# A change to a kernel

A Trainium2 kernel in raw Bass. Each change is traced through the code before it is run; then its result is given, and at the end why.

## The inputs

From the reference program:

~~~python
kernel_name = 'mk_adj_resnorm_d1_adj_r2_10415c'
_drawn_inputs = setup_inputs
def setup_inputs(seed: int=0):
    np.random.seed(seed)
    _w = jnp.asarray
    def _rec_inputs():
        import jax
        import jax.numpy as jnp
        _gk = jax.random.key(seed)
        x = -0.0002928 + 1 * jax.random.normal(jax.random.fold_in(_gk, 1), (32, 256, 256), jnp.float32)
        _a = jax.random.bernoulli(jax.random.fold_in(_gk, 2), 0.03125, (32, 256, 256))
        _a = jnp.logical_or(_a, jnp.swapaxes(_a, -1, -2))
        _a = jnp.logical_or(_a, jnp.eye(256, dtype=bool))
        adj = _a.astype(jnp.int32)
        return (x, adj)
    x, adj = _rec_inputs()
    def _L0_gnn_setup():
        import jax, jax.numpy as jnp
        import numpy as np
        L = 3
        D = 256
        B, N = (8, 512)
        EPS = 1e-05
        def layernorm(x, gamma, beta):
            mu = jnp.mean(x, axis=-1, keepdims=True)
            var = jnp.var(x, axis=-1, keepdims=True)
            return (x - mu) * jax.lax.rsqrt(var + EPS) * gamma + beta
        key = jax.random.key(seed)
        ks = jax.random.split(key, 12)
        s = 1.0 / np.sqrt(D)
        node_features = jax.random.normal(ks[0], (B, N, D), dtype=jnp.float32)
        adjacency_matrix = jax.random.randint(ks[1], (B, N, N), 0, 2, dtype=jnp.int32)
        return {'node_features': node_features, 'adjacency_matrix': adjacency_matrix, 'attn_w': jax.random.normal(ks[2], (L, 2 * D), dtype=jnp.float32) * (1.0 / np.sqrt(2 * D)), 'attn_b': jax.random.normal(ks[3], (L,), dtype=jnp.float32) * 0.01, 'W1': jax.random.normal(ks[4], (L, D, 4 * D), dtype=jnp.float32) * s, 'b1': jnp.zeros((L, 4 * D), dtype=jnp.float32), 'W2': jax.random.normal(ks[5], (L, 4 * D, D), dtype=jnp.float32) * (1.0 / np.sqrt(4 * D)), 'b2': jnp.zeros((L, D), dtype=jnp.float32), 'g1': jnp.ones((L, D), dtype=jnp.float32), 'beta1': jnp.zeros((L, D), dtype=jnp.float32), 'g2': jnp.ones((L, D), dtype=jnp.float32), 'beta2': jnp.zeros((L, D), dtype=jnp.float32)}
    _L0_gnn_all = _L0_gnn_setup()
    _L0_gnn_in = {k: v for k, v in _L0_gnn_all.items() if k in ('attn_w', 'attn_b', 'W1', 'b1', 'W2', 'b2', 'g1', 'beta1', 'g2', 'beta2')}
    del _L0_gnn_all
    return {'x': x, 'adj': adj, 'L0_gnn_attn_w': _L0_gnn_in['attn_w'], 'L0_gnn_attn_b': _L0_gnn_in['attn_b'], 'L0_gnn_W1': _L0_gnn_in['W1'], 'L0_gnn_b1': _L0_gnn_in['b1'], 'L0_gnn_W2': _L0_gnn_in['W2'], 'L0_gnn_b2': _L0_gnn_in['b2'], 'L0_gnn_g1': _L0_gnn_in['g1'], 'L0_gnn_beta1': _L0_gnn_in['beta1'], 'L0_gnn_g2': _L0_gnn_in['g2'], 'L0_gnn_beta2': _L0_gnn_in['beta2']}
def setup_inputs(seed=0):
    import zlib
    import numpy as np
    out = dict(_drawn_inputs(seed))
    spreads = {'L0_gnn_b1': (0.0, 0.1),
     'L0_gnn_b2': (0.0, 0.1),
     'L0_gnn_g1': (1.0, 0.2),
     'L0_gnn_beta1': (0.0, 0.1),
     'L0_gnn_g2': (1.0, 0.2),
     'L0_gnn_beta2': (0.0, 0.1)}
    factors = {'L0_gnn_attn_b': 64.0}
    for name, (base, spread) in spreads.items():
        noise = np.random.default_rng([zlib.crc32(name.encode()), seed]).standard_normal(out[name].shape)
        drawn = base * np.exp(spread * noise) if base else spread * noise
        out[name] = jnp.asarray(drawn.astype(out[name].dtype))
    for name, factor in factors.items():
        out[name] = (out[name] * factor).astype(out[name].dtype)
    return out
~~~

## The kernel

This version passes the check below. Parts that the changes do not touch are left out, as marked.

~~~python
from contextlib import ExitStack, nullcontext
import concourse.bass as bass
from concourse import mybir
F32 = mybir.dt.float32
BF16 = mybir.dt.bfloat16
F16 = mybir.dt.float16
I32 = mybir.dt.int32
U8 = mybir.dt.uint8
ALU = mybir.AluOpType
ACT = mybir.ActivationFunctionType
P = 128
EPS = 1e-5
# ... lines 13 to 15 left out
class Unit:
    def __init__(self, pair, c):
        self.pair, self.c = pair, c
        self.par = c % 2
        self.half = pair + c // 2
        self.n = 2 * pair + c
    def plus(self, k):
        return Unit(self.pair, self.c + k)
def not_first(w):
    return not (isinstance(w.n, int) and w.n == 0)
def runs(keys, cuts):
    a = 0
    for b in range(1, len(keys) + 1):
        if b == len(keys) or keys[b] != keys[a] or b in cuts:
# ... lines 30 to 33 left out
def gnn_kernel(nc, x, adj, attn_w, attn_b, W1, b1, W2, b2, g1, beta1, g2, beta2, out):
    B, N, D = x.shape
    L, _, F = W1.shape
    R = N // P
    G = 2
    T = G * R
    TOK = T * P
    KD = D // P
    FC = F // P
    PL = B // G
    U = L * PL
    PAIRS = U // 2
    TD = T * D
    NB1 = 3
    def layer(u):
        return u // PL if 0 <= u < U else None
    x_d = x.rearrange("(u g) (r q) d -> u q g r d", g=G, q=P)
    out_d = out.rearrange("(u g) (r q) d -> u q g r d", g=G, q=P)
    adj_d = adj.rearrange("(u g) (r q) j -> u q g r j", g=G, q=P)
    MASK_BYTES = P * T * N * 2
    mask_store = nc.dram_tensor("mask_store", [PL * MASK_BYTES], U8, kind="Internal").ap()
    with ExitStack() as ctx:
# ... lines 56 to 59 left out
        def sem(name):
            return ctx.enter_context(nc.semaphore(name))
        x_store = sb("x_store", [P, PL * TD], F32)
        w_stage = [x_store[:, l * KD * F:(l + 1) * KD * F] for l in range(2 * L)]
        w1_stage = [w_stage[2 * l].rearrange("p (k f) -> p k f", k=KD) for l in range(L)]
        w2_stage = [w_stage[2 * l + 1].rearrange("p (c d) -> p c d", c=FC) for l in range(L)]
        w1_hi = sb("w1_hi", [P, L, KD, F], BF16)
        w1_lo = sb("w1_lo", [P, L, KD, F], BF16)
        w2_hi = sb("w2_hi", [P, L, FC, D], BF16)
        w2_lo = sb("w2_lo", [P, L, FC, D], BF16)
        g1_col = sb("g1_col", [P, L, KD], F32)
        beta1_col = sb("beta1_col", [P, L, KD], F32)
        b1_col = sb("b1_col", [P, L, FC], F32)
        g1_row = sb("g1_row", [P, L, D], F32)
        shift1_row = sb("shift1_row", [P, L, D], F32)
        g2_row = sb("g2_row", [P, L, D], F32)
        beta2_row = sb("beta2_row", [P, L, D], F32)
        attn_row = sb("attn_row", [P, L, 2 * D], F32)
        attn_b_row = sb("attn_b_row", [P, L], F32)
        ident = sb("ident", [P, P], F32)
        neg_eye = sb("neg_eye", [P, R, N], F32)
        eps_c = sb("eps_c", [P, T], F32)
        mhalf_c = sb("mhalf_c", [P, T], F32)
# ... lines 83 to 89 stand in the diff
        e1 = sb("e1", [P, T, N], F32)
        e2 = sb("e2", [P, T, N], F32)
        pt_hi = sb("pt_hi", [P, G, R, N], F16)
        pt_lo = sb("pt_lo", [P, G, R, N], F16)
        x_hi = sb("x_hi", [P, T, D], BF16)
        x_lo = sb("x_lo", [P, T, D], BF16)
        nrm = [sb(f"nrm{i}", [P, T, D], F32) for i in range(2)]
        nt_hi = [sb(f"nt_hi{i}", [P, KD, TOK], F16) for i in range(2)]
        nt_lo = [sb(f"nt_lo{i}", [P, KD, TOK], F16) for i in range(2)]
# ... lines 99 to 101 left out
        zb = sb("zb", [P, T, D], F32)
        b2_row = zb[:, 0:L, :]
# ... lines 104 to 117 left out
        nmr = sb("nmr", [P, T], F32)
        s_bank = psum("s_bank", [P, G, N], F32)
        xb = psum("xb", [P, 2 * 512], F32)
        f1_bank = [psum(f"f1_bank{i}", [P, TOK], F32) for i in range(NB1)]
        f2_bank = psum("f2_bank", [P, T, D], F32)
        xb_pt = xb[:].rearrange("p (g c i) -> p g c i", g=G, c=R)
        xb_agg = xb[:].rearrange("p (t d) -> p t d", t=T)
        xb_nt = xb[:].rearrange("p (k n) -> p k n", k=KD)
        s_x = [sem(f"s_x{i}") for i in range(2)]
        s_adj = [sem(f"s_adj{i}") for i in range(2)]
# ... lines 128 to 135 stand in the diff
        s_w = [sem(f"s_w{i}") for i in range(2 * L)]
        s_const = sem("s_const")
        s_ident = sem("s_ident")
        s_whi = sem("s_whi")
        s_wlo = sem("s_wlo")
        s_b1ps = sem("s_b1ps")
        s_b1 = sem("s_b1")
        s_shift = sem("s_shift")
# ... lines 144 to 156 left out
        s_xhi = sem("s_xhi")
        s_xlo = sem("s_xlo")
# ... lines 159 to 169 left out
        s_gelu = sem("s_gelu")
# ... lines 171 to 176 left out
        s_n2 = sem("s_n2")
        s_xa1 = sem("s_xa1")
        s_xa = sem("s_xa")
        s_fin = sem("s_fin")
        s_nmr = sem("s_nmr")
        s_norm3 = sem("s_norm3")
        FIN0 = (L - 1) * PL
        CUTS = (1, FIN0 // 2 + 1, FIN0 // 2 + 2)
        def stored_mask(at):
            return mask_store[bass.ds(at, MASK_BYTES)].rearrange("(q b) -> q b", q=P)
        def mask_bytes(w):
            return mask[w.par][:].rearrange("q t d -> q (t d)").bitcast(U8)
        block = ctx.enter_context(nc.Block())
        @block.sync
        def _(sp):
            def load_x(w, l, p):
                if l == 0:
                    src = x_d[p]
                else:
                    sp.wait_ge(s_xstore[w.par], 16 * (w.half - PL // 2 + 1))
                    src = x_store[:, bass.ts(p, TD)].rearrange("q (t d) -> q t d", t=T)
                dst = x_in[w.par][:].rearrange("q (g r) d -> q g r d", g=G) if l == 0 else x_in[w.par][:]
                sp.dma_start(dst, src).then_inc(s_x[w.par], 16)
            def load_adj(w, p):
                dst = adj_in[w.par].rearrange("q (g r) d -> q g r d", g=G)
                sp.dma_start(dst, adj_d[p]).then_inc(s_adj[w.par], 16)
            def load_mask(w, l, at):
                if l == 1:
                    sp.wait_ge(s_mstore[w.par], 16 * (PL // 2))
                sp.wait_ge(s_smax, w.n - 1)
# ... lines 207 to 212 stand in the diff
            row(attn_b_row[:], attn_b.partition_broadcast(P), s_attn_p)
            load_adj(u0, 0)
            load_x(u0.plus(1), 0, 1)
            load_adj(u0.plus(1), 1)
            with nc.allow_non_contiguous_dma(reason="a few parameters, feature on the partition"):
# ... lines 218 to 239 stand in the diff
            def step(u, key):
                l_prev, l_x, l_next, l_fin = key
                last = L - 1
                places = {}
                for k, l in ((-1, l_prev), (-2, l_fin), (3, l_x), (4, l_next)):
                    if l is not None:
                        v = u.n + k - PL * l
                        if k == 4 and l > 0:
                            v = v * MASK_BYTES
                        places[k, l] = v if isinstance(v, int) else sp.snap(v)
                def at(k, l):
# ... lines 251 to 260 stand in the diff
                    sp.dma_start(x_store[:, bass.ts(at(-1, l_prev), TD)].rearrange("q (t d) -> q t d", t=T),
                                 zb[:]).then_inc(s_xstore[v.par], 16)
# ... lines 263 to 270 stand in the diff
                    load_x(v, l_x, at(3, l_x))
                if l_next == 0:
                    v = u.plus(4)
                    sp.wait_ge(s_conv, v.n - 1)
                    load_adj(v, at(4, 0))
                elif l_next is not None:
# ... lines 277 to 286 stand in the diff
                pe.wait_ge(s_dots, 2 * T * (w.n + 1))
                pe.wait_ge(s_smax, w.n)
                for t in range(T):
                    mm = pe.transpose(s_bank[:, t // R, (t % R) * P:(t % R + 1) * P],
                                      dots[:, 1, t:t + 1].to_broadcast([P, P]), ident[:])
                mm.then_inc(s_sj, 1)
            def p_transposes(w):
                pe.wait_ge(s_p, T * (w.n + 1))
                pe.wait_ge(s_ntlo, w.n)
                for t in range(T):
                    for c in range(R):
                        mm = pe.transpose(xb_pt[:, t // R, c, (t % R) * P:(t % R + 1) * P],
                                          e1[:, t, c * P:(c + 1) * P], ident[:])
                mm.then_inc(s_pt, 1)
            def aggregate(w):
                pe.wait_ge(s_ptlo, w.n + 1)
                pe.wait_ge(s_xlo, w.n + 1)
                for t in range(T):
                    g, r = t // R, t % R
                    parts = [(a, b, c) for c in range(R) for a, b in ((pt_hi, x_hi), (pt_hi, x_lo), (pt_lo, x_hi))]
                    for i, (a, b, c) in enumerate(parts):
                        mm = pe.matmul(xb_agg[:, t, :], a[:, g, c, r * P:(r + 1) * P], b[:, g * R + c, :],
                                       start=(i == 0), stop=(i == len(parts) - 1))
                    if r == R - 1:
                        mm.then_inc(s_agg, 1)
            def n_transposes(w):
                pe.wait_ge(s_n1, w.n + 1)
                for k in range(KD):
                    for t in range(T):
                        mm = pe.transpose(xb_nt[:, k, t * P:(t + 1) * P],
                                          nrm[w.par][:, t, k * P:(k + 1) * P], ident[:])
                mm.then_inc(s_nt, 1)
            def hidden(u, l, c):
                if c == 0:
                    pe.wait_ge(s_ntlo, u.n + 1)
                pe.wait_ge(s_gelu, FC * u.n + max(0, c - NB1 + 1))
                parts = [(a, b, k) for k in range(KD) for a, b in ((w1_hi, nt_hi), (w1_hi, nt_lo), (w1_lo, nt_hi))]
                for i, (a, b, k) in enumerate(parts):
                    mm = pe.matmul(f1_bank[c % NB1][:], a[:, l, k, c * P:(c + 1) * P], b[u.par][:, k, :],
                                   start=(i == 0), stop=(i == len(parts) - 1))
                mm.then_inc(s_f1, 1)
            def project(u, l, c):
                pe.wait_ge(s_glo, FC * u.n + c + 1)
                if c == 0:
                    pe.wait_ge(s_z, u.n)
                for t in range(T):
                    for i, (a, b) in enumerate(((g_hi, w2_hi), (g_hi, w2_lo), (g_lo, w2_hi))):
                        mm = pe.matmul(f2_bank[:, t, :], a[c % 3][:, t * P:(t + 1) * P], b[:, l, c, :],
                                       start=(c == 0 and i == 0 and t % 2 == 0), stop=(c == FC - 1 and i == 2),
                                       skip_group_check=True)
                mm.then_inc(s_f2, 1)
            pe.wait_ge(s_ident, 1)
            scores(Unit(0, 0))
# ... lines 340 to 363 stand in the diff
                project(u, l, 1)
                if mid:
                    aggregate(u.plus(1))
                hidden(u, l, 4)
                project(u, l, 2)
                hidden(u, l, 5)
                project(u, l, 3)
                hidden(u, l, 6)
                project(u, l, 4)
                hidden(u, l, 7)
                if mid:
                    n_transposes(u.plus(1))
                project(u, l, 5)
                if front:
# ... lines 378 to 386 stand in the diff
        @block.scalar
        def _(act):
            def exps(w):
                act.wait_ge(s_bias, w.n + 1)
                act.wait_ge(s_pt, w.n)
                for t in range(T):
                    act.activation(e1[:, t, :], ty[:, t, :], ACT.Exp, bias=bias1[:, t:t + 1]).then_inc(s_exp, 1)
                    act.activation(e2[:, t, :], ty[:, t, :], ACT.Exp, bias=bias2[:, t:t + 1],
                                   scale=SLOPE).then_inc(s_exp, 1)
            def p_high(w):
                act.wait_ge(s_pt, w.n + 1)
                act.wait_ge(s_agg, G * w.n)
                act.activation(pt_hi[:].rearrange("p g c i -> p (g c i)"), xb[:], ACT.Identity).then_inc(s_pthi, 1)
            def x_high(w):
                act.wait_ge(s_x[w.par], 16 * (w.half + 1))
                act.wait_ge(s_agg, G * w.n)
                act.activation(x_hi[:], x_in[w.par][:], ACT.Identity).then_inc(s_xhi, 1)
            def n_high(w):
                act.wait_ge(s_nt, w.n + 1)
                act.activation(nt_hi[w.par][:].rearrange("p k n -> p (k n)"), xb[:], ACT.Identity)\
                   .then_inc(s_nthi, 1)
            def gelu(u, l, c):
                act.wait_ge(s_f1, FC * u.n + c + 1)
                act.wait_ge(s_glo, FC * u.n + max(0, c - 1))
                act.activation(g_f[c % 2][:], f1_bank[c % NB1][:], ACT.Gelu, bias=b1_col[:, l, c:c + 1])\
                   .then_inc(s_gelu, 1)
            def g_high(u, c):
                act.wait_ge(s_gelu, FC * u.n + c + 1)
                act.wait_ge(s_f2, FC * u.n + max(0, c - 2))
                act.activation(g_hi[c % 3][:], g_f[c % 2][:], ACT.Identity).then_inc(s_ghi, 1)
            def store_mask(w):
                act.wait_ge(s_conv, w.n + 1)
                act.dma_start(stored_mask(w.n * MASK_BYTES), mask_bytes(w)).then_inc(s_mstore[w.par], 16)
# ... lines 420 to 452 stand in the diff
                    p_high(u.plus(1))
                for c in (1, 2):
                    gelu(u, l, c)
                    g_high(u, c)
                if exp_:
                    exps(u.plus(2))
                for c in range(3, FC):
                    gelu(u, l, c)
                    g_high(u, c)
                    if c == 4:
                        if exp_:
# ... lines 464 to 477 stand in the diff
            for k in (-2, -1):
                final_norm(Unit(PAIRS, k))
        @block.vector
        def _(dve):
            def node_dots(w, l, which=(1, 0)):
                if 1 in which:
                    dve.wait_ge(s_x[w.par], 16 * (w.half + 1))
                    dve.wait_ge(s_sj, w.n)
                    dve.wait_ge(s_bias, w.n)
                for s in which:
                    for t in range(T):
                        i = (1 - s) * T + t
                        dve.wait_ge(s_dots, 2 * T * w.n + max(0, i - 1))
                        dve.scalar_tensor_tensor(junk[t % 2][:], x_in[w.par][:, t, :], 1.0,
                                                     attn_row[:, l, s * D:(s + 1) * D], ALU.mult, ALU.mult,
                                                     accum_out=dots[:, s, t:t + 1]).then_inc(s_dots, 1)
            def make_mask(w):
                dve.wait_ge(s_adj[w.par], 16 * (w.half + 1))
                if not_first(w):
                    dve.wait_ge(s_smax, w.n - 1)
                dve.wait_ge(s_mstore[w.par], 16 * w.half)
                eye = neg_eye[:].rearrange("p r n -> p (r n)")
                for g in range(G):
                    v = dve.tensor_tensor(mask[w.par][:, g * R:(g + 1) * R, :].rearrange("p r n -> p (r n)"),
                                          adj_in[w.par][:, g * R:(g + 1) * R, :].rearrange("p r n -> p (r n)"),
# ... lines 503 to 505 left out
                m = mask[w.par][:].rearrange("p t n -> p (t n)")
                dve.tensor_scalar(m, m, MASKED, None, ALU.mult).then_inc(s_conv, 1)
            def row_max(w, l):
# ... lines 509 to 511 left out
                else:
                    dve.wait_ge(s_mask[w.par], 16 * (w.half - PL // 2 + 1))
                dve.wait_ge(s_dots, 2 * T * (w.n + 1))
                dve.wait_ge(s_exp, 2 * T * w.n)
                dve.tensor_scalar(cb[:], dots[:, 0, :], attn_b_row[:, l:l + 1], None, ALU.add).then_inc(s_bstep, 1)
                for t in range(T):
                    v = dve.tensor_tensor_reduce(ty[:, t, :], s_bank[:, t // R, :], mask[w.par][:, t, :], 1.0,
                                                 LEAST, ALU.add, ALU.max, smax[:, t:t + 1])
# ... lines 520 to 522 left out
                dve.tensor_tensor(zm[:], smax[:], cb[:], ALU.add).then_inc(s_bstep, 1)
                dve.wait_ge(s_bstep, 3 * w.n + 2)
                dve.scalar_tensor_tensor(rmax[:], zm[:], SLOPE, zm[:], ALU.mult, ALU.max).then_inc(s_bstep, 1)
                dve.wait_ge(s_bstep, 3 * w.n + 3)
                dve.tensor_tensor(bias1[:], cb[:], rmax[:], ALU.subtract)
                dve.scalar_tensor_tensor(bias2[:], cb[:], SLOPE, rmax[:], ALU.mult, ALU.subtract).then_inc(s_bias, 1)
            def combine(w):
                for t in range(T):
                    dve.wait_ge(s_exp, 2 * T * w.n + 2 * t + 2)
                    dve.scalar_tensor_tensor(e1[:, t, :], e1[:, t, :], 1.0, e2[:, t, :], ALU.mult, ALU.max,
                                             accum_out=den[:, t:t + 1]).then_inc(s_p, 1)
                dve.wait_ge(s_p, T * (w.n + 1))
                dve.reciprocal(rden[w.par][:], den[:]).then_inc(s_rden, 1)
            def p_low(w):
# ... lines 537 to 545 stand in the diff
                dve.wait_ge(s_rden, w.n + 1)
                for t in range(T):
                    if t % R == 0:
                        dve.wait_ge(s_agg, G * w.n + t // R + 1)
                    dve.scalar_tensor_tensor(nrm[w.par][:, t, :], xb_agg[:, t, :], rden[w.par][:, t:t + 1],
                                             x_in[w.par][:, t, :],
                                             ALU.mult, ALU.add).then_inc(s_y, 1)
            def bn_halves(i, src, k, ready, per):
                dve.wait_ge(s_mv[i], k)
                for t in range(T):
                    dve.wait_ge(ready, per * k + (t + 1 if per > 1 else 1))
                    dve.bn_stats(bs[i][:, t, :], src[:, t, :]).then_inc(s_bn[i], 1)
            def mean_variance(i, k):
                dve.wait_ge((s_n1, s_n2, s_nmr)[i], k)
                dve.wait_ge(s_bn[i], T * (k + 1))
                dve.memset(marker[:], 0.0)
                for t in range(T):
                    v = dve.bn_aggr(mv[i][:, t, :], bs[i][:, t, :])
                v.then_inc(s_mv[i], 1)
            def normalise1(w):
                dve.wait_ge(s_rs[0], w.n + 1)
                for t in range(T):
                    v = dve.tensor_scalar(nrm[w.par][:, t, :], nrm[w.par][:, t, :], mv[0][:, t, 0:1], rs[0][:, t:t + 1],
                                          ALU.subtract, ALU.mult)
                v.then_inc(s_n1, 1)
            def n_low(w):
                dve.wait_ge(s_nthi, w.n + 1)
                dve.tensor_tensor(nt_lo[w.par][:].rearrange("p k n -> p (k n)"), xb[:],
                                  nt_hi[w.par][:].rearrange("p k n -> p (k n)"), ALU.subtract).then_inc(s_ntlo, 1)
            def gl(u, c):
                dve.wait_ge(s_ghi, FC * u.n + c + 1)
                dve.tensor_tensor(g_lo[c % 3][:], g_f[c % 2][:], g_hi[c % 3][:], ALU.subtract).then_inc(s_glo, 1)
            def add_ff(w, prev_last):
                dve.wait_ge(s_f2, FC * (w.n + 1))
                dve.wait_ge(s_hb, w.n + 1)
                if prev_last:
                    dve.wait_ge(s_fin, w.n - FIN0)
                else:
                    v = w.plus(-1)
                    dve.wait_ge(s_xstore[v.par], 16 * (v.half + 1))
                dve.tensor_tensor(zb[:], f2_bank[:], nrm[w.par][:], ALU.add).then_inc(s_z, 1)
            def normalise2(w):
                dve.wait_ge(s_rs[1], w.n + 1)
                for t in range(T):
                    v = dve.tensor_scalar(zb[:, t, :], zb[:, t, :], mv[1][:, t, 0:1], rs[1][:, t:t + 1],
                                          ALU.subtract, ALU.mult)
                v.then_inc(s_n2, 1)
            def final_shift(w):
# ... lines 594 to 608 stand in the diff
            node_dots(w0, 0)
# ... lines 610 to 639 stand in the diff
                    bn_halves(1, zb, t.n, s_z, 1)
# ... lines 641 to 651 stand in the diff
                if tail:
                    normalise2(t)
                if exp_:
                    combine(b)
                if mid:
                    residual(a)
                if fin_:
                    final_shift(u.plus(-2))
                gl(u, 3)
                if mid:
                    bn_halves(0, nrm[a.par], a.n, s_y, T)
                    mean_variance(0, a.n)
# ... lines 664 to 671 stand in the diff
                if l_front is not None:
                    node_dots(f, l_front, (1,))
                gl(u, 6)
                if l_front is not None:
                    node_dots(f, l_front, (0,))
                gl(u, 7)
                if mid:
# ... lines 679 to 703 stand in the diff
                pool.wait_ge(s_mv[i], k + 1)
                pool.tensor_tensor(ve[i][:], mv[i][:, :, 1], eps_c[:], ALU.add).then_inc(s_ve[i], 1)
                pool.wait_ge(s_ve[i], k + 1)
                pool.tensor_tensor(rs[i][:], ve[i][:], mhalf_c[:], ALU.pow).then_inc(s_rs[i], 1)
            def across(r, l):
                return r[:, l:l + 1, :].to_broadcast([P, T, D])
            def skip_input(u, l):
                b = nrm[u.par][:]
                pool.wait_ge(s_nt, u.n + 1)
                pool.tensor_tensor(b, b, across(g1_row, l), ALU.mult).then_inc(s_hb1, 1)
                pool.wait_ge(s_hb1, u.n + 1)
                pool.tensor_tensor(b, b, across(shift1_row, l), ALU.add).then_inc(s_hb, 1)
            def new_x(w, l):
                pool.wait_ge(s_n2, w.n + 1)
                pool.tensor_tensor(zb[:], zb[:], across(g2_row, l), ALU.mult).then_inc(s_xa1, 1)
                pool.wait_ge(s_xa1, w.n + 1)
# ... lines 720 to 728 stand in the diff
            pool.memset(mhalf_c[:], -0.5).then_inc(s_const, 1)
            pool.wait_ge(s_const, 1)
            pool.affine_select(out=ident[:], in_=ident[:], compare_op=ALU.is_equal, fill=0.0, base=0,
                               pattern=[[-1, P]], channel_multiplier=1).then_inc(s_ident, 1)
            for r in range(R):
# ... lines 734 to 764 stand in the diff
    import numpy as _np
    import concourse.bacc as _bacc
    from concourse import mybir as _mybir
    from concourse.bass_utils import run_bass_kernel_spmd as _run
    nc = _bacc.Bacc("TRN2", target_bir_lowering=False, num_devices=1)
# ... lines 770 to 778 left out
~~~

## The check

Each version is built for the chip and then run in the instruction-level simulator with its race detector on. The run must end, and the outputs must be finite and agree with the reference within bounds. A version can fail by a data race, a semaphore race, a deadlock, NaN or inf, wrong values, a read of memory that it has not written, or a refusal by the build. The simulator fills memory that was never written with NaN and refuses most reads of bytes that still belong to an earlier tile.

## Change 1, to the kernel above

~~~diff
--- before.py
+++ after.py
@@ -83,7 +83,6 @@
         x_in = [sb(f"x_in{i}", [P, T, D], F32) for i in range(2)]
         stage = [sb(f"stage{i}", [P, T, D], F32) for i in range(2)]
         adj_in = [s[:].bitcast(I32) for s in stage]
-        x0_in, fin = stage
         mask = [sb(f"mask{i}", [P, T, N], BF16) for i in range(2)]
         junk = [sb(f"junk{i}", [P, D], F32) for i in range(2)]
         ty = sb("ty", [P, T, D], F32)
@@ -128,8 +127,8 @@
         s_mask = [sem(f"s_mask{i}") for i in range(2)]
         s_mstore = [sem(f"s_mstore{i}") for i in range(2)]
         s_xstore = [sem(f"s_xstore{i}") for i in range(2)]
-        s_x0 = sem("s_x0in")
-        s_out = sem("s_out")
+        s_x0 = [sem(f"s_x0in{i}") for i in range(2)]
+        s_out = [sem(f"s_out{i}") for i in range(2)]
         s_attn_p = sem("s_attn_p")
         s_col = sem("s_col")
         s_row = sem("s_row")
@@ -207,6 +206,9 @@
                 sp.dma_start(mask_bytes(w), stored_mask(at)).then_inc(s_mask[w.par], 16)
             def row(dst, src, s):
                 sp.dma_start(dst, src).then_inc(s, 16)
+            def load_weights(l):
+                sp.dma_start(w1_stage[l], W1[l].rearrange("(k p) f -> p k f", p=P)).then_inc(s_w[2 * l], 16)
+                sp.dma_start(w2_stage[l], W2[l].rearrange("(c p) d -> p c d", p=P)).then_inc(s_w[2 * l + 1], 16)
             u0 = Unit(0, 0)
             load_x(u0, 0, 0)
             row(attn_row[:], attn_w.partition_broadcast(P), s_attn_p)
@@ -218,22 +220,21 @@
                 row(g1_col[:], g1.rearrange("l (k p) -> p l k", p=P), s_col)
                 row(beta1_col[:], beta1.rearrange("l (k p) -> p l k", p=P), s_col)
                 row(b1_col[:], b1.rearrange("l (c p) -> p l c", p=P), s_col)
-            for l in range(L):
-                sp.dma_start(w1_stage[l], W1[l].rearrange("(k p) f -> p k f", p=P)).then_inc(s_w[2 * l], 16)
-                sp.dma_start(w2_stage[l], W2[l].rearrange("(c p) d -> p c d", p=P)).then_inc(s_w[2 * l + 1], 16)
-                if l == 0:
-                    row(g1_row[:], g1.partition_broadcast(P), s_row)
-                    row(shift1_row[:], beta1.partition_broadcast(P), s_row)
-                    row(b2_row, b2.partition_broadcast(P), s_row)
-                    row(g2_row[:], g2.partition_broadcast(P), s_row)
-                    row(beta2_row[:], beta2.partition_broadcast(P), s_row)
+            load_weights(0)
+            row(g1_row[:], g1.partition_broadcast(P), s_row)
+            row(shift1_row[:], beta1.partition_broadcast(P), s_row)
+            row(b2_row, b2.partition_broadcast(P), s_row)
+            row(g2_row[:], g2.partition_broadcast(P), s_row)
+            row(beta2_row[:], beta2.partition_broadcast(P), s_row)
             for k in range(2):
                 sp.wait_ge(s_conv, k + 1)
                 load_adj(u0.plus(k + 2), k + 2)
+            for l in range(1, L):
+                load_weights(l)
             sp.wait_ge(s_y, T)
             load_x(u0.plus(2), 0, 2)
-            sp.wait_ge(s_wlo, 2 * L)
-            sp.wait_ge(s_whi, 2 * L)
+            sp.wait_ge(s_wlo, 2)
+            sp.wait_ge(s_whi, 2)
             sp.wait_ge(s_b1ps, 1)
             def step_key(u):
                 return (layer(u - 1), layer(u + 3), layer(u + 4), layer(u - 2))
@@ -251,10 +252,9 @@
                     return places[k, l]
                 if l_prev == last:
                     v = u.plus(-1)
-                    if not (isinstance(v.n, int) and v.n == FIN0):
-                        sp.wait_ge(s_fin, v.n - FIN0)
-                    sp.dma_start(x0_in[:].rearrange("q (g r) d -> q g r d", g=G), x_d[at(-1, last)])\
-                      .then_inc(s_x0, 16)
+                    sp.wait_ge(s_out[v.par], 16 * (v.half - FIN0 // 2))
+                    sp.dma_start(stage[v.par][:].rearrange("q (g r) d -> q g r d", g=G), x_d[at(-1, last)])\
+                      .then_inc(s_x0[v.par], 16)
                 elif l_prev is not None:
                     v = u.plus(-1)
                     sp.wait_ge(s_xa, v.n + 1)
@@ -263,8 +263,8 @@
                 if l_fin == last:
                     v = u.plus(-2)
                     sp.wait_ge(s_norm3, v.n - FIN0 + 1)
-                    sp.dma_start(out_d[at(-2, last)], fin[:].rearrange("q (g r) d -> q g r d", g=G))\
-                      .then_inc(s_out, 16)
+                    sp.dma_start(out_d[at(-2, last)], stage[v.par][:].rearrange("q (g r) d -> q g r d", g=G))\
+                      .then_inc(s_out[v.par], 16)
                 if l_x is not None:
                     v = u.plus(3)
                     sp.wait_ge(s_y, T * (v.n - 1))
@@ -277,10 +277,15 @@
                     load_mask(u.plus(4), l_next, at(4, l_next))
             keys = [(step_key(2 * j), step_key(2 * j + 1)) for j in range(PAIRS + 1)]
             for a, b in runs(keys, CUTS):
+                if a == 1:
+                    sp.wait_ge(s_wlo, 2 * L)
+                    sp.wait_ge(s_whi, 2 * L)
+                    sp.wait_ge(s_b1ps, 2)
                 with over_pairs(sp, a, b) as j:
                     for c in range(2):
                         step(Unit(j, c), keys[a][c])
-            sp.wait_ge(s_out, 16 * PL)
+            for i in range(2):
+                sp.wait_ge(s_out[i], 16 * (PL // 2))
         @block.tensor
         def _(pe):
             def scores(w):
@@ -340,24 +345,31 @@
             scores(Unit(0, 1))
             p_transposes(Unit(0, 0))
             aggregate(Unit(0, 0))
+            def shift_through_w1(bank, layers):
+                for l in layers:
+                    pe.wait_ge(s_w[2 * l], 16)
+                    for c in range(FC):
+                        for k in range(KD):
+                            mm = pe.matmul(bank[:, l * FC + c:l * FC + c + 1], w1_stage[l][:, k, c * P:(c + 1) * P],
+                                           beta1_col[:, l, k:k + 1], start=(k == 0), stop=(k == KD - 1))
+                mm.then_inc(s_b1ps, 1)
             pe.wait_ge(s_col, 48)
-            for l in range(L):
-                pe.wait_ge(s_w[2 * l], 16)
-                for c in range(FC):
-                    for k in range(KD):
-                        mm = pe.matmul(f1_bank[0][:, l * FC + c:l * FC + c + 1], w1_stage[l][:, k, c * P:(c + 1) * P],
-                                       beta1_col[:, l, k:k + 1], start=(k == 0), stop=(k == KD - 1))
-            mm.then_inc(s_b1ps, 1)
+            shift_through_w1(f1_bank[0], [0])
             n_transposes(Unit(0, 0))
             scores(Unit(0, 2))
             pe.wait_ge(s_b1, 1)
-            pe.wait_ge(s_wlo, 2 * L)
-            pe.wait_ge(s_whi, 2 * L)
-            def iteration(u, l, mid, front):
+            pe.wait_ge(s_wlo, 2)
+            pe.wait_ge(s_whi, 2)
+            def iteration(u, l, mid, front, second):
                 hidden(u, l, 0)
                 if mid:
                     p_transposes(u.plus(1))
+                if second:
+                    pe.wait_ge(s_gelu, FC)
+                    shift_through_w1(f1_bank[2], range(1, L))
                 hidden(u, l, 1)
+                if second:
+                    pe.wait_ge(s_b1, 2)
                 hidden(u, l, 2)
                 project(u, l, 0)
                 hidden(u, l, 3)
@@ -378,9 +390,12 @@
                     scores(u.plus(3))
                 project(u, l, 6)
                 project(u, l, 7)
-            keys = [tuple((layer(2 * j + c), layer(2 * j + c + 1) is not None, layer(2 * j + c + 3) is not None)
-                          for c in range(2)) for j in range(PAIRS)]
+            keys = [tuple((layer(u), layer(u + 1) is not None, layer(u + 3) is not None, u == 1)
+                          for u in (2 * j, 2 * j + 1)) for j in range(PAIRS)]
             for a, b in runs(keys, CUTS):
+                if a == 1:
+                    pe.wait_ge(s_wlo, 2 * L)
+                    pe.wait_ge(s_whi, 2 * L)
                 with over_pairs(pe, a, b) as j:
                     for c in range(2):
                         iteration(Unit(j, c), *keys[a][c])
@@ -420,33 +435,32 @@
             def final_norm(w):
                 act.wait_ge(s_nmr, w.n - FIN0 + 1)
                 for t in range(T):
-                    a = act.activation(fin[:, t, :], fin[:, t, :], ACT.Identity, bias=nmr[:, t:t + 1],
+                    a = act.activation(stage[w.par][:, t, :], stage[w.par][:, t, :], ACT.Identity, bias=nmr[:, t:t + 1],
                                        scale=rs[2][:, t:t + 1])
                 a.then_inc(s_norm3, 1)
-            store_mask(Unit(0, 0))
-            exps(Unit(0, 0))
-            act.wait_ge(s_col, 48)
-            act.wait_ge(s_w[0], 16)
-            def split_high(l):
+            def split_w1_high(l):
                 act.wait_ge(s_w[2 * l], 16)
                 for k in range(KD):
                     a = act.activation(w1_hi[:, l, k, :], w1_stage[l][:, k, :], ACT.Identity,
                                        scale=g1_col[:, l, k:k + 1])
                 a.then_inc(s_whi, 1)
+            def split_w2_high(l):
                 act.wait_ge(s_w[2 * l + 1], 16)
                 act.activation(w2_hi[:, l, :, :], w2_stage[l], ACT.Identity).then_inc(s_whi, 1)
             w0, w1 = Unit(0, 0), Unit(0, 1)
+            store_mask(w0)
+            exps(w0)
             x_high(w0)
             p_high(w0)
+            act.wait_ge(s_col, 48)
+            split_w1_high(0)
             store_mask(w1)
             exps(w1)
-            split_high(0)
+            split_w2_high(0)
             n_high(w0)
             x_high(w1)
-            split_high(1)
-            split_high(2)
             store_mask(Unit(0, 2))
-            def iteration(u, l, mid, exp_, l_front, fin_):
+            def iteration(u, l, mid, exp_, l_front, fin_, split):
                 gelu(u, l, 0)
                 g_high(u, 0)
                 if mid:
@@ -464,14 +478,21 @@
                             x_high(u.plus(2))
                         if fin_:
                             final_norm(u.plus(-2))
+                    if split and c == 4:
+                        split_w1_high(split)
+                    if split and c == 6:
+                        split_w2_high(split)
                     if c == FC - 2 and l_front == 0:
                         store_mask(u.plus(3))
                 if mid:
                     n_high(u.plus(1))
             act.wait_ge(s_b1, 1)
-            keys = [tuple((layer(u), layer(u + 1) is not None, layer(u + 2) is not None, layer(u + 3), layer(u - 2) == L - 1)
+            keys = [tuple((layer(u), layer(u + 1) is not None, layer(u + 2) is not None, layer(u + 3), layer(u - 2) == L - 1,
+                           u + 1 if u < 2 else None)
                           for u in (2 * j, 2 * j + 1)) for j in range(PAIRS)]
             for a, b in runs(keys, CUTS):
+                if a == 1:
+                    act.wait_ge(s_b1, 2)
                 with over_pairs(act, a, b) as j:
                     for c in range(2):
                         iteration(Unit(j, c), *keys[a][c])
@@ -537,9 +558,6 @@
                 dve.wait_ge(s_pthi, w.n + 1)
                 dve.tensor_tensor(pt_lo[:].rearrange("p g c i -> p (g c i)"), xb[:],
                                   pt_hi[:].rearrange("p g c i -> p (g c i)"), ALU.subtract).then_inc(s_ptlo, 1)
-            def x_low(w):
-                dve.wait_ge(s_xhi, w.n + 1)
-                dve.tensor_tensor(x_lo[:], x_in[w.par][:], x_hi[:], ALU.subtract).then_inc(s_xlo, 1)
             def residual(w):
                 if not_first(w):
                     dve.wait_ge(s_z, w.n - 1)
@@ -594,15 +612,20 @@
                 dve.wait_ge(s_rs[2], w.n - FIN0 + 1)
                 dve.scalar_tensor_tensor(nmr[:], mv[2][:, :, 0], -1.0, rs[2][:], ALU.mult, ALU.mult)\
                    .then_inc(s_nmr, 1)
-            def split_low(l):
+            def split_w1_low(l):
                 dve.wait_ge(s_whi, 2 * l + 1)
                 for k in range(KD):
                     v = dve.scalar_tensor_tensor(w1_lo[:, l, k, :], w1_stage[l][:, k, :], g1_col[:, l, k:k + 1],
                                                  w1_hi[:, l, k, :], ALU.mult, ALU.subtract)
                 v.then_inc(s_wlo, 1)
+            def split_w2_low(l):
                 dve.wait_ge(s_whi, 2 * l + 2)
                 dve.tensor_tensor(w2_lo[:, l, :, :], w2_stage[l], w2_hi[:, l, :, :], ALU.subtract)\
                    .then_inc(s_wlo, 1)
+            def add_b1(bank, la, lb):
+                dve.wait_ge(s_b1ps, 1 if la == 0 else 2)
+                b1 = b1_col[:, la:lb, :].rearrange("p l c -> p (l c)")
+                dve.tensor_tensor(b1, bank[:, la * FC:lb * FC], b1, ALU.add).then_inc(s_b1, 1)
             dve.wait_ge(s_attn_p, 32)
             dve.wait_ge(s_const, 4)
             w0, w1, w2 = Unit(0, 0), Unit(0, 1), Unit(0, 2)
@@ -610,30 +633,23 @@
             make_mask(w0)
             row_max(w0, 0)
             node_dots(w1, 0)
+            combine(w0)
             make_mask(w1)
-            combine(w0)
             row_max(w1, 0)
-            x_low(w0)
             p_low(w0)
+            split_w1_low(0)
             residual(w0)
             bn_halves(0, nrm[0], 0, s_y, T)
             mean_variance(0, 0)
             combine(w1)
             normalise1(w0)
-            split_low(0)
-            dve.wait_ge(s_row, 80)
-            dve.tensor_tensor(shift1_row[:], shift1_row[:], b2_row, ALU.add).then_inc(s_shift, 1)
-            dve.wait_ge(s_b1ps, 1)
-            dve.tensor_tensor(b1_col[:].rearrange("p l c -> p (l c)"), f1_bank[0][:, 0:L * FC],
-                              b1_col[:].rearrange("p l c -> p (l c)"), ALU.add).then_inc(s_b1, 1)
+            add_b1(f1_bank[0], 0, 1)
+            split_w2_low(0)
             n_low(w0)
-            x_low(w1)
             node_dots(w2, 0)
             make_mask(w2)
             row_max(w2, 0)
-            split_low(1)
-            split_low(2)
-            def iteration(u, l_front, exp_, mid, tail, prev_last, fin_):
+            def iteration(u, l_front, exp_, mid, tail, prev_last, fin_, split):
                 a, b, f, t = u.plus(1), u.plus(2), u.plus(3), u.plus(-1)
                 if tail:
                     add_ff(t, prev_last)
@@ -641,11 +657,13 @@
                 gl(u, 0)
                 if mid:
                     p_low(a)
+                if split == 2:
+                    add_b1(f1_bank[2], 1, L)
                 if tail:
                     mean_variance(1, t.n)
                 gl(u, 1)
                 if fin_:
-                    bn_halves(2, fin, u.n - 2 - FIN0, s_fin, 1)
+                    bn_halves(2, stage[u.par], u.n - 2 - FIN0, s_fin, 1)
                 gl(u, 2)
                 if fin_:
                     mean_variance(2, u.n - 2 - FIN0)
@@ -664,8 +682,8 @@
                 gl(u, 4)
                 if l_front == 0:
                     make_mask(f)
-                if exp_:
-                    x_low(b)
+                if split:
+                    split_w1_low(split)
                 gl(u, 5)
                 if mid:
                     normalise1(a)
@@ -679,25 +697,36 @@
                     n_low(a)
                 if l_front is not None:
                     row_max(f, l_front)
+                if split:
+                    split_w2_low(split)
             def key(u):
                 return (layer(u + 3), layer(u + 2) is not None, layer(u + 1) is not None,
-                        layer(u - 1) is not None, layer(u - 2) == L - 1, layer(u - 2) == L - 1)
+                        layer(u - 1) is not None, layer(u - 2) == L - 1, layer(u - 2) == L - 1,
+                        u + 1 if u < 2 else None)
             keys = [(key(2 * j), key(2 * j + 1)) for j in range(PAIRS)]
             for a, b in runs(keys, CUTS):
                 with over_pairs(dve, a, b) as j:
                     for c in range(2):
                         iteration(Unit(j, c), *keys[a][c])
             end = Unit(PAIRS, 0)
-            add_ff(end.plus(-1), True)
+            w, v = end.plus(-1), end.plus(-2)
+            add_ff(w, True)
             bn_halves(1, zb, U - 1, s_z, 1)
             mean_variance(1, U - 1)
-            bn_halves(2, fin, U - 2 - FIN0, s_fin, 1)
-            mean_variance(2, U - 2 - FIN0)
-            final_shift(end.plus(-2))
-            normalise2(end.plus(-1))
-            bn_halves(2, fin, U - 1 - FIN0, s_fin, 1)
-            mean_variance(2, U - 1 - FIN0)
-            final_shift(end.plus(-1))
+            bn_halves(2, stage[v.par], v.n - FIN0, s_fin, 1)
+            mean_variance(2, v.n - FIN0)
+            normalise2(w)
+            final_shift(v)
+            dve.wait_ge(s_n2, U)
+            dve.tensor_tensor(zb[:], zb[:], g2_row[:, L - 1:L, :].to_broadcast([P, T, D]), ALU.mult).then_inc(s_xa1, 1)
+            dve.wait_ge(s_xa1, U)
+            dve.tensor_tensor(zb[:], zb[:], beta2_row[:, L - 1:L, :].to_broadcast([P, T, D]), ALU.add).then_inc(s_xa, 1)
+            dve.wait_ge(s_xa, U)
+            dve.wait_ge(s_x0[w.par], 16 * (PL // 2))
+            dve.tensor_tensor(stage[w.par][:], zb[:], stage[w.par][:], ALU.add).then_inc(s_fin, 1)
+            bn_halves(2, stage[w.par], w.n - FIN0, s_fin, 1)
+            mean_variance(2, w.n - FIN0)
+            final_shift(w)
         @block.gpsimd
         def _(pool):
             def rstd(i, k):
@@ -720,9 +749,11 @@
                 pool.tensor_tensor(zb[:], zb[:], across(beta2_row, l), ALU.add).then_inc(s_xa, 1)
             def final_sum(w):
                 pool.wait_ge(s_xa, w.n + 1)
-                pool.wait_ge(s_x0, 16 * (w.n - FIN0 + 1))
-                pool.wait_ge(s_out, 16 * (w.n - FIN0))
-                pool.tensor_tensor(fin[:], zb[:], x0_in[:], ALU.add).then_inc(s_fin, 1)
+                pool.wait_ge(s_x0[w.par], 16 * (w.half - FIN0 // 2 + 1))
+                pool.tensor_tensor(stage[w.par][:], zb[:], stage[w.par][:], ALU.add).then_inc(s_fin, 1)
+            def x_low(w):
+                pool.wait_ge(s_xhi, w.n + 1)
+                pool.tensor_tensor(x_lo[:], x_in[w.par][:], x_hi[:], ALU.subtract).then_inc(s_xlo, 1)
             pool.memset(ident[:], 1.0)
             pool.memset(neg_eye[:], -1.0)
             pool.memset(eps_c[:], EPS)
@@ -734,31 +765,39 @@
                 v = pool.affine_select(out=neg_eye[:, r, :], in_=neg_eye[:, r, :], compare_op=ALU.is_equal, fill=0.0,
                                        base=r * P, pattern=[[-1, N]], channel_multiplier=1)
             v.then_inc(s_const, 3)
+            x_low(Unit(0, 0))
             rstd(0, 0)
             pool.wait_ge(s_row, 80)
+            pool.tensor_tensor(shift1_row[:], shift1_row[:], b2_row, ALU.add).then_inc(s_shift, 1)
             pool.wait_ge(s_shift, 1)
-            def iteration(u, l, l_tail, mid, fin_tail, fin_):
+            x_low(Unit(0, 1))
+            def iteration(u, l, l_tail, mid, fin_tail, fin_, exp_):
                 t = u.plus(-1)
+                if l is not None:
+                    skip_input(u, l)
                 if l_tail is not None:
                     rstd(1, t.n)
                 if fin_:
                     rstd(2, u.n - 2 - FIN0)
                 if l_tail is not None:
                     new_x(t, l_tail)
+                if mid:
+                    rstd(0, u.n + 1)
                 if fin_tail:
                     final_sum(t)
-                if mid:
-                    rstd(0, u.n + 1)
-                if l is not None:
-                    skip_input(u, l)
+                if exp_:
+                    x_low(u.plus(2))
             def key(u):
                 return (layer(u), layer(u - 1), layer(u + 1) is not None and layer(u) is not None,
-                        layer(u - 1) == L - 1, layer(u - 2) == L - 1)
-            keys = [(key(2 * j), key(2 * j + 1)) for j in range(PAIRS + 1)]
+                        layer(u - 1) == L - 1, layer(u - 2) == L - 1, layer(u + 2) is not None)
+            keys = [(key(2 * j), key(2 * j + 1)) for j in range(PAIRS)]
             for a, b in runs(keys, CUTS):
                 with over_pairs(pool, a, b) as j:
                     for c in range(2):
                         iteration(Unit(j, c), *keys[a][c])
+            rstd(1, U - 1)
+            rstd(2, U - 2 - FIN0)
+            rstd(2, U - 1 - FIN0)
 _INS = ['x', 'adj', 'L0_gnn_attn_w', 'L0_gnn_attn_b', 'L0_gnn_W1', 'L0_gnn_b1', 'L0_gnn_W2', 'L0_gnn_b2',
         'L0_gnn_g1', 'L0_gnn_beta1', 'L0_gnn_g2', 'L0_gnn_beta2']
 def kernel(**inputs):
~~~

### Trace

1. Hunks in diff order.
 - Buffers: `x0_in, fin = stage` goes; `stage[par]` now holds x0, the sum and the result.
 - `s_x0` and `s_out` become pairs.
 - SP: `load_weights(l)`; layers 1 and 2 load after two adj loads; prologue waits drop to 2, the full waits move to `a == 1`; x0 load waits `s_out[par]`; final waits are per parity.
 - PE: `shift_through_w1`, layers 1..2 into `f1_bank[2]` during unit 1.
 - ACT: `final_norm` on `stage[w.par]`; weight splits at c == 4 and c == 6 of units 0 and 1; wait on `s_b1` 2.
 - DVE: `x_low` leaves; splits and `add_b1` are spread out; the tail does the last `new_x` and sum itself.
 - Pool: gains `x_low` and the `shift1_row` add, a new order, and three `rstd` calls at the end.

2. Sizes. B=32, PL=16, U=48, PAIRS=24, T=4, FIN0=32, CUTS=(1,17,18). Each `w_stage` is 2048 columns, two x_store slots of 1024. Is a weight overwritten early? Pair 0 stores only slot 0 (step 1), inside W1 of layer 0, guarded by `s_wlo` 2, `s_whi` 2 and `s_b1ps` 1. Slot 1 follows at step 2, behind `s_wlo` 6, `s_whi` 6 and `s_b1ps` 2. No overlap.

3. Can those waits at `a == 1` hang? DVE unit 0 splits layer 1 (`s_whi` 3, 4) and unit 1 splits layer 2 (5, 6). ACT issues the matching highs at c == 4 and 6. DVE unit 1 also needs x(4) and adj(4), which steps 0 and 1 issue. `load_x` of unit 4 waits `s_y` 12, met by `residual(2)`, which precedes `node_dots(4)` in unit 1. The chain advances.

4. The late b1 path. PE unit 1 waits `s_gelu` 8; bank 2 was last read by gelu c=5 of unit 0, count 6. It writes columns 8..23, `s_b1ps` becomes 2, and DVE `add_b1(f1_bank[2], 1, L)` makes `s_b1` 2 before `hidden(u, l, 2)` reuses the bank. DVE first does `p_low(2)`, whose transposes PE issued before the shift. ACT gelu reads only columns 0..7 of `b1_col` meanwhile. Each column's start/stop group finishes before the next opens. Clean.

5. Prologue order. DVE `combine(w0)` needs `exps(w0)`, issued right after `store_mask(w0)`. PE `scores(1)` needs dots(1), issued before the combine. `p_low(w0)` needs `p_high(w0)`, and `split_w1_low(0)` needs the ACT split issued next. `residual(w0)` needs aggregate(0), whose `s_xlo` 1 comes from Pool after `s_xhi` 1. `split_w2_low(0)` needs `s_whi` 2, issued before `n_high`. No cycle.

6. `x_low` on Pool: all operands are SBUF. ACT rewrites `x_hi` after `s_agg` 2*w.n, and that aggregate waited for `s_xlo`. Reloading `x_in` waits for `s_y`, behind the same aggregate. `b2_row` lies in `zb`; Pool reads it after `s_row` 80, and DVE `add_ff(0)` waits `s_hb` 1, which follows `s_shift`. Ordered.

7. Counts at the tail. Pool iterates u=0..47: `new_x` for 0..46, `final_sum` for 32..46, `rstd(2)` for k=0..13, then 14 and 15 after the loop. DVE brings `s_xa1` and `s_xa` from 47 to 48 and `s_fin` from 15 to 16. Could its increment meet Pool's wait for 47? `add_ff(47)` first waits `s_fin` 15, so unit 46 has passed all of those. `s_x0[1]` reaches 128 for the eight odd units. The counts agree.

8. The removed wait: `pool.wait_ge(s_out, 16 * (w.n - FIN0))` made the sum of unit w wait for the output of w-1, hence for `final_norm(w-1)`. That also protected the single copies `nmr` and `rs[2]`. What protects them now? `stage` has two copies; these two do not.

9. Middle trip, unit 40. ACT runs `final_norm(40)` in iteration 42 at c == 4. The next rewrite of `rs[2]` is `rstd(2, 9)` in iteration 43, after `mean_variance(2, 9)`. DVE reaches that after `gl(43, 2)`, which waits for `g_high(43, 2)` on ACT, behind `final_norm(40)`. The Trainium skill's PSUM page calls ScalarE's queue strict FIFO, with attached increments firing at completion. The loop is ordered by the g_high count.

10. Last trip. After iteration 47 ACT runs `final_norm(46)`: it waits `s_nmr` 15, then reads `nmr[:, t:t + 1]` and `rs[2][:, t:t + 1]` in four activations and raises `s_norm3` to 15. DVE, having issued `final_shift(v)` for 46, waits `s_n2` 48, `s_xa1` 48, `s_xa` 48, `s_x0[1]` 128 and `s_fin` 16, then runs `mean_variance(2, 15)`, which waits `s_nmr` 15 (its own increment) and `s_bn[2]`. Pool's `rstd(2, 15)` then waits `s_mv[2]` 16 and `s_ve[2]` 16, and writes `rs[2]`. DVE `final_shift(47)` waits `s_rs[2]` 16 and writes `nmr`.

11. Does any of those imply `s_norm3` 15? `s_x0[1]` is the only one raised through SP. SP step 48 first waits `s_out[1]` at 16*(23-16)=112, the outputs of units 33..45, and issues x0(47). Only afterwards does its l_fin part wait `s_norm3` 15 for unit 46. Step 47 asked only for 14. The output of 46 raises `s_out[0]`, which no one reads before SP's end. No later g_high exists, since gelu work ended with unit 47. `rstd`, `mean_variance` and `final_shift` are all printed and carry no wait on `s_norm3`.

12. So ACT's reads of `rs[2]` and `nmr` for unit 46 are unordered against Pool's write of `rs[2]` and DVE's write of `nmr` for unit 47. Several DVE passes lie between in time, so values may well come out right, but no semaphore makes ACT finish first.

13. `stage` itself: x0(34) waits `s_out[0]` 16, the output of 32, and `final_sum` waits its own parity's x0. The DVE tail on `stage[1]` follows x0(47). No fault there.

14. Weighing: weight staging, the late b1 sum and Pool's `x_low` are closed by named waits. The open place is the tail, where removing the serial output wait took away the only order between `final_norm(46)` and the rewriting of the shared statistics. The path exists on every run, so a detector working from semaphore order should report a data race on `rs[2]` or `nmr`. A pass would require it to judge by simulated time only.

Verdict before the run: it fails with a data race (chance of passing: 12 in 100).

### Result

The version failed with a data race.

~~~text
RaceCondition: Single-core race (core 0)
WRITE(rs2) without proper synchronization with prior op READ(rs2) which is Activation instruction #1378, but this WRITE is only synchronized with Activation instructions through #1377.
Prior Instruction I-5984 : ACT Activation wait:S[s_nmr]>=15 out=[dt.float32@stage0_set:[[1024, 128], [1, 256]]] in=[dt.float32@stage0_set:[[1024, 128], [1, 256]], dt.float32@nmr_set:[[4, 128], [1, 1]], dt.float32@rs2_set:[[4, 128], [1, 1]], 0] func=ActivationFunctionType.Identity 
Current Instruction I-9757 :  PL TensorTensor wait:S[s_ve2]>=16 out=[dt.float32@rs2_set:[[4, 128], [1, 4]]] in=[dt.float32@ve2_set:[[4, 128], [1, 4]], dt.float32@mhalf_c_set:[[4, 128], [1, 4]]] op=AluOpType.pow  update:S[s_rs2]++1
~~~

## Trying a fix

Step 12 found this: the READ of `rs2` waits `s_nmr` 15, so it is `final_norm(46)`; the WRITE waits `s_ve2` 16, so it is `rstd(2, 15)`. Pool needs `s_norm3` 15 before that write; DVE's `nmr` write then follows through `s_rs[2]` 16.

~~~diff
--- before.py
+++ after.py
@@ -798,4 +798,5 @@
             rstd(1, U - 1)
             rstd(2, U - 2 - FIN0)
+            pool.wait_ge(s_norm3, U - 1 - FIN0)
             rstd(2, U - 1 - FIN0)
 _INS = ['x', 'adj', 'L0_gnn_attn_w', 'L0_gnn_attn_b', 'L0_gnn_W1', 'L0_gnn_b1', 'L0_gnn_W2', 'L0_gnn_b2',
~~~

`U - 1 - FIN0` is 15, raised by the last of unit 46's four activations, so all reads of `rs[2]` and `nmr` precede Pool's write and, through `s_rs[2]` 16, DVE's. No cycle arises: `final_norm(46)` needs only `s_nmr` 15, fed by `rstd(2, 14)`, which Pool issued earlier. The increment to 16 follows ACT's increment to 15, so the wait brings no semaphore race. The remaining risk is a fault hidden behind the first report. Chance of passing: 91 in 100.

The patched version passed the check.

The pass confirms that ordering Pool's last `rstd` behind `s_norm3` 15 suffices for this check; the patched version was not run on a chip. It cures the fault and keeps the whole change. It gives up the overlap of that `rstd` with `final_norm(46)`. The wait also holds the add into `ve[2]`, which ACT does not read; it could stand before the pow instead, a place no run tested.

## Why change 1 failed

The deciding rule comes from the message and the code: a write must be ordered by semaphores after an earlier read of the same bytes on another engine. In the passing kernel `pool.wait_ge(s_out, 16 * (w.n - FIN0))` held the sum of unit 47 until the output of 46, which SP sends only after `s_norm3` 15.

The Trainium skill's overview page says that engines synchronise only through semaphores, so the order is missing on a chip too. Several DVE and Pool instructions separate the accesses, so whether values would be harmed is open: not run.

The trace in hindsight. Steps 8, 10 and 11 decided it, and they hold: the removed output wait, the last trip, and the absence of any other route to `s_norm3` 15. Recounted, 47-32=15 and 16*(23-16)=112 hold. The message settles which of step 12's two buffers is reported, `rs[2]`; the `nmr` pair has the same gap but is not named, and the patched version orders it as well. Step 9's order for the loop trips, through g_high, agrees with the pass, since the patched version adds no wait there. Step 14's doubt, that the detector might judge by simulated time only, is settled against it. No deciding step rested on left-out lines.

To carry over. When a buffer is doubled and its serialising output wait is dropped, check which single-copy companions, here `rs[2]` and `nmr`, that wait also protected. Check them again in the tail, where the loop's incidental orderings have ended.
